# A change to a kernel

A Trainium2 kernel in raw Bass. Each change is traced through the code before it is run; then its result is given, and at the end why.

## The inputs

From the reference program:

~~~python
kernel_name = 'mk_conv_preact_d4_conv_nchw256_r4_baff97'
~~~

The reference program's inputs, by name, type and shape:

~~~text
x: float32 [32, 64, 28, 28]
L0_conv_fc1_w: float32 [16, 64]
L0_conv_fc2_w: float32 [256, 16]
L0_conv_fc2_b: float32 [256]
L0_conv_weight: float32 [4, 64, 64, 3, 3]
L1_conv_weight: float32 [64, 64, 3, 3]
L1_conv_w_scale: float32 [4]
L1_conv_ps_scale_p: float32 [4]
L1_conv_ps_scale_n: float32 [4]
L3_conv_w_proj: float32 [192, 64]
L3_conv_b_proj: float32 [192]
L3_conv_gn_w: float32 [64]
L3_conv_gn_b: float32 [64]
L3_conv_w_out: float32 [64, 64]
L3_conv_b_out: float32 [64]
~~~

## The kernel

This version passes the check below. Parts that the changes do not touch are left out, as marked.

~~~python
from contextlib import ExitStack
import numpy as np
import concourse.bass as bass
from concourse import mybir
B, C, H, W = 32, 64, 28, 28
T = H * W
NP = B // 2
HC = H // 2
CH = HC * W
BANK = 512
HID, KEXP = 16, 4
NG, GC = 4, 16
HP, WP = H + 2, W + 2
FLAT = HP * WP - 2
NH, DK = 4, 16
TT = 4 * W
NT = T // TT
NU = NT * NH
# ... lines 19 to 21 left out
MAGIC = 1.5 * 2.0**23
QN, QP, QW = -128.0, 127.0, 3.0
F32, BF16, F16 = mybir.dt.float32, mybir.dt.bfloat16, mybir.dt.float16
# ... lines 25 to 27 left out
FIELDS = [
    ("ident", 128), ("pair_mean", 128), ("fold", 64), ("dct", TT),
    ("fc1", 2 * HID), ("fc2", KEXP * 128), ("fc2_b", KEXP),
    ("l1_sw", NG), ("l1_sps", NG), ("l1_sign", 1),
    ("wq", 128), ("wk", 128), ("wv", 128), ("bq", 1), ("bk", 1), ("bv", 1),
    ("gn_w", 1), ("gn_b", 1), ("w_out", C), ("b_out", 1),
# ... lines 34 to 40 left out
W0_COLS = KEXP * C * 9
W1_ROWS = GC * 3 * 2
W1_COLS = NG * 3 * 128
ROWS_HM, ROWS_L, ROWS_ALL = DK * 6, DK * 7, DK * 7 + 2
def build(nc, x_in, params, w0_in, w1_in, out):
    ctx = ExitStack()
    with ctx:
        def sb(name, shape, dt=F32):
            return ctx.enter_context(nc.sbuf_tensor(name, shape, dt))
        def sem(name):
            return ctx.enter_context(nc.semaphore(name))
        x = sb("x", [128, NP, T])
        par = sb("par", [128, PARAMS])
        def P(name, rows=128):
            return par[0:rows, AT[name][0]:AT[name][1]]
# ... lines 56 to 58 left out
        magic = sb("magic", [128, 1])
# ... lines 60 to 72 left out
        cut = [0]
        def part(shape, dt=F32):
            n = int(np.prod(shape[1:])) * mybir.dt.size(dt) // 4
            a = arena[0:shape[0], cut[0]:cut[0] + n]
            cut[0] += n
            assert cut[0] <= ARENA, cut[0]
            if dt is not F32:
                a = a.bitcast(dt)
            names = " ".join("abcde"[:len(shape) - 1])
            if len(shape) > 2:
                a = a.rearrange(f"p ({names}) -> p {names}", **dict(zip("abcde", shape[1:])))
            return a
        w0 = part([128, KEXP, C * 9])
        agg = part([128, C * 9])
        aggd = part([128, 9, 2, C])
        convw = [part([128, 9, 128]) for _ in range(2)]
        pad0 = [part([128, HP, WP]) for _ in range(2)]
        pooled = part([128, NP])
        hid = part([2 * HID, NP])
        logit = part([128, NP, KEXP])
# ... lines 93 to 105 stand in the diff
        sps = part([128, NG])
        sps_rest = part([128, NG])
        sps_part = part([128, 3, NG], BF16)
# ... lines 109 to 125 stand in the diff
        k32 = part([128, T])
        rest = part([128, T])
        q_parts = part([128, 3, T], BF16)
        k_parts = part([128, 3, T], BF16)
        mx = [part([TT, 2, NU]) for _ in range(2)]
        mx_all = part([TT, NU])
        neg32 = part([NU, TT])
        negm = part([NU, 2, TT], BF16)
        heads = [part([128, T]) for _ in range(4)]
        den_packed = part([NH * DEN_ROWS, T // DEN_ROWS])
        den_row = part([NH, T])
        den = part([128, T])
        q_bias = part([128, 1])
# ... lines 139 to 145 stand in the diff
        def halves(a):
            return a.rearrange("p (c n) -> p c n", c=2)
        def xp(p):
            return x[:, bass.ds(p, 1), :].rearrange("p a t -> p (a t)")
        def col(a, p):
            return a[:, bass.ds(p, 1)]
        def lin(f, s0, i, per):
            return f(s0) if i is None else i * (f(s0 + per) - f(s0)) + f(s0)
        s_par = sem("s_par")
        s_w1 = sem("s_w1")
# ... lines 156 to 163 left out
        s_l0v = sem("s_l0v")
        s_l0t = sem("s_l0t")
        s_l0s = sem("s_l0s")
        s_agg = sem("s_agg")
        s_aggt = sem("s_aggt")
        s_convw = sem("s_convw")
# ... lines 170 to 175 stand in the diff
        s_split = sem("s_split")
        s_shift = [sem(f"s_shift{n}") for n in range(2)]
        s_psum1 = sem("s_psum1")
        s_round = sem("s_round")
        s_quant = sem("s_quant")
# ... lines 181 to 189 stand in the diff
        s_mrow = sem("s_mrow")
        s_s = sem("s_s")
        s_taken = sem("s_taken")
        s_pv = sem("s_pv")
        s_acc = sem("s_acc")
        s_packed = sem("s_packed")
# ... lines 196 to 205 left out
        s_passed = {e: sem(f"s_passed_{e}".replace(".", "_"))
                    for e in (nc.sync.engine, nc.gpsimd.engine, nc.vector.engine)}
        s_init = sem("s_init")
# ... lines 209 to 242 left out
        U_ACC0 = 2 * (NT - 1) + 3
# ... lines 244 to 272 left out
        def at_pair(p, i):
            return p if i is None else 2 * i + p
        def wait_apart(eng, semaphore, value):
            eng.wait_ge(semaphore, value)
            if not isinstance(value, int):
                eng.sem_inc(s_passed[eng.engine], 1)
        @block.sync
        def _(sp):
            sp.dma_start(par[:, :], params).then_inc(s_par, 16)
            x_dram = x_in.rearrange("(n i) c h w -> (i c) n (h w)", i=2)
            out_dram = out.rearrange("(n i) c h w -> (i c) n (h w)", i=2)
            for q in range(4):
                for i2 in range(2):
                    sp.dma_start(x[i2 * C:(i2 + 1) * C, 4 * q:4 * q + 4, :],
                                 x_in.rearrange("(n i) c h w -> i c n (h w)", i=2)[i2, :, 4 * q:4 * q + 4, :]
                                 ).then_inc(s_x[q], 16)
                if q == 0:
                    sp.dma_start(w0[:, :, :].rearrange("p k n -> p (k n)"), w0_in).then_inc(s_par, 16)
            sp.dma_start(w1_raw.rearrange("p g y n -> p (g y n)"), w1_in).then_inc(s_w1, 16)
            def shift_step(p, i):
                wait_apart(sp, s_split, lin(lambda q: q + 1, p, i, 2))
                for im in range(2):
                    if p >= 1:
# ... lines 296 to 302 stand in the diff
            pair_steps(shift_step, sp)
            def stack(im, s, i):
                to = (s + 3) % 4
                for h in range(NH):
                    r = im * C + h * DK
                    qp, kp = q_parts[r:r + DK, :, :], k_parts[r:r + DK, :, :]
                    for part in range(2):
                        rows = slice(part * 3 * DK, (part + 1) * 3 * DK)
                        sp.dma_start(qs[to][rows, h, :],
                                     qp[:, part:part + 1, :].to_broadcast([DK, 3, T])).then_inc(s_stack[im], 16)
                        sp.dma_start(ks[to][rows, h, :], kp[:, :, :]).then_inc(s_stack[im], 16)
                    sp.dma_start(qs[to][ROWS_HM:ROWS_L, h, :], qp[:, 2, :]).then_inc(s_stack[im], 16)
                    sp.dma_start(ks[to][ROWS_HM:ROWS_L, h, :], kp[:, 0, :]).then_inc(s_stack[im], 16)
            def minus_max(n, s, i):
                wait_apart(sp, s_negm, 1 if s < 0 else lin(lambda t: t + 2, s, i, 4))
# ... lines 318 to 324 stand in the diff
            minus_max(0, -1, None)
            sp.wait_ge(s_pool, 18)
            stack(0, -1, None)
            def l3_dma(s, i):
                if s + 1 < B:
                    minus_max((s + 1) % 4, s, i)
                if has_qk(s):
                    wait_apart(sp, s_pool, lin(lambda t: n_pool(t) + 9, s, i, 4))
                    if s >= 1:
                        wait_apart(sp, s_s, lin(lambda t: NU * t, s, i, 4))
                    stack(0, s, i)
                if has_v(s):
                    if s >= 1:
                        wait_apart(sp, s_s, lin(lambda t: NU * t, s, i, 4))
                    stack(1, s, i)
                if s % 2 == 1 and s >= 3:
                    p = (s - 3) // 2
                    wait_apart(sp, s_done, lin(lambda t: (t - 1) // 2, s, i, 4))
                    pr = p if i is None else 2 * i + p
                    sp.dma_start(out_dram[:, bass.ds(pr, 1), :].rearrange("c n t -> c (n t)"),
                                 xp(pr)).then_inc(s_out, 16)
            l3_steps(l3_dma, sp)
            sp.wait_ge(s_done, NP)
            sp.dma_start(out_dram[:, NP - 1, :], x[:, NP - 1, :]).then_inc(s_out, 16)
# ... lines 349 to 362 stand in the diff
                    if k == 0 and dma_done is not None:
                        for im in range(2):
                            wait_apart(pool, s_stack[im], dma_done)
                    nc.gpsimd.tensor_copy(to[:, 0, :], full[:, :]).then_inc(s_pool, 1)
                    pool.wait_ge(s_pool, n(4 * k + 1))
                    nc.gpsimd.tensor_tensor(rest[:, :], full[:, :], to[:, 0, :], ALU.subtract).then_inc(s_pool, 1)
# ... lines 369 to 371 left out
                    nc.gpsimd.tensor_copy(to[:, 1, :], rest[:, :]).then_inc(s_pool, 1)
                    pool.wait_ge(s_pool, n(4 * k + 3))
                    nc.gpsimd.tensor_tensor(to[:, 2, :], rest[:, :], to[:, 1, :], ALU.subtract).then_inc(s_pool, 1)
                    between[k + 1]()
                    wait_apart(pool, s_pool, n(4 * k + 4))
            def add_xs(p):
                nc.gpsimd.tensor_tensor(xp(p), xp(p), xs[:, :], ALU.add).then_inc(s_pool, 1)
# ... lines 379 to 390 left out
            def fan_out(n16, before):
# ... lines 392 to 394 left out
                src = den_row[:, :]
                (row, _), (step, cols) = list(src.ap)
                pool.dma_start(den[:, :], bass.AP(src.tensor, src.offset, [[row, NH], [0, 2 * DK], [step, cols]])
                               ).then_inc(s_den, 16)
            def divide(img, n16):
                a = heads[img % 4][:, :]
                pool.wait_ge(s_den, n16)
                nc.gpsimd.tensor_tensor(a, a, den[:, :], ALU.mult).then_inc(s_head, 1)
# ... lines 403 to 425 left out
            def out_step(n, k, p):
                wait_apart(pool, s_gate, k)
                nc.gpsimd.tensor_tensor(xp(p), xp(p), proj[:, :], ALU.add).then_inc(s_pool, 1)
                nc.gpsimd.tensor_tensor(gate[:, :], proj[:, :], gate[:, :], ALU.mult).then_inc(s_pool, 1)
                wait_apart(pool, s_pool, n(2))
                nc.gpsimd.tensor_tensor(xp(p), xp(p), gate[:, :], ALU.add).then_inc(s_done, 1)
# ... lines 432 to 438 left out
        def _(act):
# ... lines 440 to 445 left out
            def l0(p, i):
                act.wait_ge(s_aggt, lin(lambda q: q + 1, p, i, 2))
                if p >= 2:
                    act.wait_ge(s_conv, lin(lambda q: 2 * (q - 1), p, i, 2))
                nc.scalar.activation(convw[p % 2][:, :, :].rearrange("p (b t) n -> p b (t n)", b=3),
                                     ps[:, 0:3, 0:3 * 128], ACT.Copy).then_inc(s_convw, 1)
            pair_steps(l0, act)
# ... lines 453 to 463 stand in the diff
            def quantise(p, i):
                for u in range(2 * NG):
                    act.wait_ge(s_psum1, lin(lambda q: 8 * q + u + 1, p, i, 2))
                    if 8 * p + u >= 4:
                        act.wait_ge(s_quant, lin(lambda q: 8 * q + u - 3, p, i, 2))
# ... lines 469 to 486 stand in the diff
                act.wait_ge(s_s, n + 1)
                nc.scalar.activation(halves(q32), two(2 * place), ACT.Identity, bias=q_bias[:, 0:1],
                                     scale=DK**0.5).then_inc(s_taken, 1)
            def take_k(n, place):
                act.wait_ge(s_s, n + 1)
                nc.scalar.activation(halves(k32), two(2 * place), ACT.Identity, bias=P("bk"),
                                     scale=1.0).then_inc(s_taken, 1)
            def take_v(n, place, a, b):
                act.wait_ge(s_s, n + 1)
                for k, (t0, t1) in enumerate(((0, 4), (4, NT))):
                    src = ps[0:TT, 2 * place + k, 0:(t1 - t0) * 128].rearrange(
                        "p (t i h d) -> p i t h d", i=2, h=NH, d=DK)
                    for im, to in enumerate((a, b)):
                        last = nc.scalar.activation(to[:, t0:t1, :, 0:DK], src[:, im], ACT.Copy)
                last.then_inc(s_taken, 1)
            def take_mt(n, place, img):
# ... lines 503 to 505 left out
                nc.scalar.activation(neg32[:, :], ps[0:NU, 2 * place, 0:TT], ACT.Copy,
                                     scale=-1.0).then_inc(s_taken, 1)
            def take_out(n, place):
                act.wait_ge(s_s, n + 1)
                nc.scalar.activation(halves(proj), two(2 * place), ACT.Identity, bias=half_b_out[:, 0:1],
                                     scale=0.5).then_inc(s_taken, 1)
                act.wait_ge(s_taken, n + 1)
                nc.scalar.activation(gate[:, :], proj[:, :], ACT.Tanh).then_inc(s_gate, 1)
            def take_heads(img, c, pv):
# ... lines 515 to 521 stand in the diff
            take_mt(3, 1, 0)
            act.wait_ge(s_pool, 9)
            take_q(4, 0)
            take_k(5, 1)
            def l3(s, i):
                for what in ring(s):
                    n = lin(lambda t: at_ring(t, what), s, i, 4)
# ... lines 529 to 532 left out
                    elif what == "k":
                        take_k(n, place)
                    elif what == "v":
                        take_v(n, place, vs[(s + 2) % 4], vs[(s + 3) % 4])
                    elif what == "mt":
                        take_mt(n, place, lin(lambda t: t + 1, s, i, 4))
                    elif what == "out":
# ... lines 540 to 542 left out
                    else:
# ... lines 544 to 547 left out
                        nc.scalar.activation(probs[w % 2][:, 2 * pair:2 * pair + 2, :],
                                             two(2 * place, rows=slice(0, TT)), ACT.Exp).then_inc(s_taken, 1)
                        if what == 1 and s >= 1:
                            take_heads(s - 1, 1, lin(lambda t: NW * t, s, i, 4))
                        if what == U_ACC0:
                            take_heads(s, 0, lin(lambda t: NW * t + NT, s, i, 4))
# ... lines 554 to 559 left out
        def _(pe):
            def group_stats(layer, bank=7):
                pe.wait_ge(s_stat, 2 * layer + 1)
                nc.tensor.matmul(ps[:, bank, 0:NP], P("pair_mean"), chan[:, :],
                                 start=True, stop=True).then_inc(s_gmean, 1)
                pe.wait_ge(s_stat, 2 * layer + 2)
                nc.tensor.matmul(ps[:, bank, NP:2 * NP], P("pair_mean"), tot[:, :],
# ... lines 567 to 570 left out
            nc.tensor.matmul(ps[0:2 * HID, 6, 0:NP], P("fc1"), pooled[:, :], start=True, stop=True).then_inc(s_l0t, 1)
            pe.wait_ge(s_l0v, 2)
            for k in range(KEXP):
                last = nc.tensor.matmul(ps[:, 5, k * NP:(k + 1) * NP],
                                        P("fc2", 2 * HID)[:, k * 128:(k + 1) * 128],
                                        hid[:, :], start=True, stop=True)
            last.then_inc(s_l0t, 1)
            def l0_transpose(p, i):
# ... lines 579 to 581 left out
                for t in range(9):
                    last = nc.tensor.transpose(ps[:, t // 3, (t % 3) * 128:(t % 3 + 1) * 128],
                                               aggd[:, t, :, :].rearrange("p a b -> p (a b)"), P("ident"))
                last.then_inc(s_aggt, 1)
            def l0(p, i):
# ... lines 587 to 590 left out
                for c in range(2):
                    bank = 3 + 2 * (p % 2) + c
                    if p >= 2:
                        pe.wait_ge(s_added, lin(lambda q: 2 * (q - 2) + c + 1, p, i, 2))
                    for t in range(9):
                        y, z = t // 3 + c * HC, t % 3
                        last = nc.tensor.matmul(ps[:, bank, 0:CH], convw[p % 2][:, t, :],
                                                pad0[p % 2][:, y:y + HC, z:z + W],
                                                start=(t == 0), stop=(t == 8))
                    last.then_inc(s_conv, 1)
                    if c == 0 and p + 1 < NP:
# ... lines 602 to 608 stand in the diff
                    for g in range(NG):
                        u = NG * im + g
                        if 8 * p + u >= 2:
                            pe.wait_ge(s_round, lin(lambda q: 8 * q + u - 1, p, i, 2))
                        for c in range(2):
                            for y in range(3):
                                at = (y + c * HC) * WP
                                rhs = shifted[im][:, g, at:at + HC * WP].rearrange(
                                    "p (y x) -> p y x", x=WP)[:, :, 0:W]
                                last = nc.tensor.matmul(ps[:, 2 * (u % 2) + c, 0:CH], w1[:, g, y, :], rhs,
                                                        start=(y == 0), stop=(y == 2))
                        last.then_inc(s_psum1, 1)
            def l1_sum(p, i):
                bank = 4 + 2 * (p % 2)
                pe.wait_ge(s_quant, lin(lambda q: 8 * (q + 1), p, i, 2))
                if p >= 2:
                    pe.wait_ge(s_sumx, lin(lambda q: q - 1, p, i, 2))
                for c in range(2):
                    for n in range(3 * NG):
                        g, k = n // 3, n % 3
                        for im in range(2):
                            last = nc.tensor.matmul(
                                ps[im * C:(im + 1) * C, bank + c, 0:CH], sdiag[:, k, g, :],
                                quant[2 * (p % 2) + im][:, g, c * CH:(c + 1) * CH],
                                start=(n == 0), stop=(n == 3 * NG - 1))
                last.then_inc(s_sum, 1)
            def l1(p, i):
                l1_conv(p, i)
                if p >= 1:
                    l1_sum(p - 1, i)
# ... lines 639 to 676 stand in the diff
                last = nc.tensor.matmul(ps[im * C:(im + 1) * C, 6, 0:1], P("w_out"), P("bv"), start=True, stop=True)
            last.then_inc(s_gmean, 1)
            def max_unit(img, v, u, m, between=lambda: None, after_short=False):
                h, it = divmod(v, NT)
                for c in range(2):
                    k = 2 * u + c
                    if k >= MAX_BANKS:
                        pe.wait_ge(s_mf, 2 * m + (c + 1 - MAX_BANKS))
                    elif k < 2 and not (isinstance(m, int) and m == 0):
                        pe.wait_ge(s_mf, 2 * m + (0 if after_short else c - 1))
                    nc.tensor.matmul(ps[0:TT, BANK_MAX + k % MAX_BANKS, 0:CH],
                                     qs[img % 4][0:ROWS_L, h, it * TT:(it + 1) * TT],
                                     ks[img % 4][0:ROWS_L, h, c * CH:(c + 1) * CH], start=True, stop=True
# ... lines 690 to 692 left out
            def max_t(place):
                nc.tensor.transpose(ps[0:NU, 2 * place, 0:TT], mx_all[:, :],
                                    P("ident", TT)[:, 0:TT]).then_inc(s_s, 1)
            def qk_product(name, place):
                for c in range(2):
                    last = nc.tensor.matmul(ps[:, 2 * place + c, 0:CH], P(name), xs[:, c * CH:(c + 1) * CH],
                                            start=True, stop=True)
                last.then_inc(s_s, 1)
            def v_product(place):
                for t in range(NT):
                    last = nc.tensor.matmul(ps[0:TT, 2 * place + t // 4, (t % 4) * 128:(t % 4 + 1) * 128],
                                            xs[:, t * TT:(t + 1) * TT], P("wv"), start=True, stop=True)
                last.then_inc(s_s, 1)
            def out_product(place, img):
                for c in range(2):
                    for im in range(2):
                        last = nc.tensor.matmul(ps[im * C:(im + 1) * C, 2 * place + c, 0:CH], P("w_out"),
                                                heads[(img + im) % 4][:, c * CH:(c + 1) * CH], start=True, stop=True)
                last.then_inc(s_s, 1)
            def scores(s, u, place):
                w, pair = divmod(u, 2)
                c, jt = divmod(w, NT)
                for j in range(2):
                    h = 2 * pair + j
                    last = nc.tensor.matmul(
                        ps[0:TT, 2 * place + j, 0:CH], ks[s % 4][0:ROWS_ALL, h, jt * TT:(jt + 1) * TT],
                        qs[s % 4][0:ROWS_ALL, h, c * CH:(c + 1) * CH], start=True, stop=True)
                last.then_inc(s_s, 1)
            def weigh(s, w):
                jt = w % NT
                for h in range(NH):
                    last = nc.tensor.matmul(ps[32 * h:32 * h + 32, BANK_ACC, 0:CH], vs[s % 4][:, jt, h, :],
                                            probs[w % 2][:, h, :], start=(jt == 0), stop=(jt == NT - 1),
# ... lines 726 to 747 left out
            def l3(s, i):
                def weigh_now(u):
# ... lines 750 to 752 left out
                    elif w is not None and w >= 0:
                        if w == 0 and s >= 1 or w == NT:
                            pe.wait_ge(s_acc, lin(lambda t: 2 * t + w // NT, s, i, 4))
                        weigh(s, w)
                for what in ring(s):
# ... lines 758 to 769 left out
                    elif what == "v":
                        v_product(place)
                    elif what == "mt":
                        max_t(place)
                    elif what == "out":
# ... lines 775 to 792 left out
        def _(dve):
            v = nc.vector
            chain = [0, 0, None]
            def link(ins, apart=False):
                chain[0] += 1
                ins.then_inc(s_dve, 1)
                n = chain[0]
                n = n if chain[2] is None else chain[2] * chain[1] + n
                if apart:
                    wait_apart(dve, s_dve, n)
                else:
                    dve.wait_ge(s_dve, n)
            def stats(p):
# ... lines 806 to 809 left out
                link(v.tensor_scalar(mv[:, bass.ds(p, 1), :].rearrange("p a b -> p (a b)"), mv_pair[:, :],
                                     1.0, None, ALU.mult))
            def group_stats(layer, mean, var, gm, gr, bank=7):
                v.tensor_copy(chan[:, :], mean).then_inc(s_stat, 1)
                dve.wait_ge(s_gmean, 2 * layer + 1)
                link(v.tensor_copy(gm[:, :], ps[:, bank, 0:NP]))
                link(v.tensor_tensor(dev[:, :], mean, gm[:, :], ALU.subtract))
                link(v.tensor_tensor(tot[:, :], dev[:, :], dev[:, :], ALU.mult))
                v.tensor_tensor(tot[:, :], tot[:, :], var, ALU.add).then_inc(s_stat, 1)
                dve.wait_ge(s_gmean, 2 * layer + 2)
                v.tensor_scalar(tot[:, :], ps[:, bank, NP:2 * NP], EPS, None, ALU.add).then_inc(s_var, 1)
                dve.wait_ge(s_root, layer + 1)
                link(v.reciprocal(tmp[:, :], root[:, :]))
                link(v.tensor_tensor(tmp[:, :], tmp[:, :], tot[:, :], ALU.mult))
                link(v.tensor_tensor(tmp[:, :], tmp[:, :], root[:, :], ALU.add))
                link(v.tensor_scalar(tmp[:, :], tmp[:, :], 0.5, None, ALU.mult))
                link(v.reciprocal(gr[:, :], tmp[:, :]))
            def normalise(to, p, like=None):
                src = xp(p) if like is None else like(xp(p))
                return v.tensor_scalar(to, src, col(gmean, p), col(grstd, p), ALU.subtract, ALU.mult)
            def looped(step, eng_range, links):
                first, rounds, size = eng_range
                start, chain[1] = chain[0], links
                with dve.Fori(0, rounds) as i:
                    chain[2] = i
                    for j in range(size):
                        step(first + j, i)
                    assert chain[0] - start == links, chain[0] - start
                chain[0], chain[2] = start + links * rounds, None
            v.memset(aggd[:, :, :, :], 0.0).then_inc(s_init, 1)
            for b in pad0:
                last = v.memset(b[:, :, :], 0.0)
            last.then_inc(s_init, 1)
            dve.wait_ge(s_init, 2)
            for p in range(NP):
                if p % 4 == 0:
# ... lines 846 to 851 stand in the diff
            v.tensor_scalar(hid[:, :], ps[0:2 * HID, 6, 0:NP], 0.0, None, ALU.max).then_inc(s_l0v, 1)
            dve.wait_ge(s_l0t, 2)
            for k in range(KEXP):
                last = v.tensor_scalar(logit[:, :, k], ps[:, 5, k * NP:(k + 1) * NP], P("fc2_b")[:, k:k + 1],
                                       1.0 / HID**0.5, ALU.add, ALU.mult)
            link(last)
            link(v.tensor_reduce(lmax[:, :], logit[:, :, :], AX.X, ALU.max))
            v.tensor_tensor(logit[:, :, :], logit[:, :, :],
                            lmax[:, :].unsqueeze(2).to_broadcast([128, NP, KEXP]), ALU.subtract).then_inc(s_l0v, 1)
            dve.wait_ge(s_l0s, 1)
            link(v.tensor_reduce(lmax[:, :], prob[:, :, :], AX.X, ALU.add))
            link(v.reciprocal(lmax[:, :], lmax[:, :]))
            link(v.tensor_tensor(prob[:, :, :], prob[:, :, :],
                                 lmax[:, :].unsqueeze(2).to_broadcast([128, NP, KEXP]), ALU.mult))
            def mix(p, i):
                pr = at_pair(p, i)
                def weight(k):
                    return prob[:, bass.ds(pr, 1), k]
                if p >= 1:
                    dve.wait_ge(s_agg, lin(lambda q: q, p, i, 2))
                link(v.tensor_scalar(agg[:, :], w0[:, 0, :], weight(0), None, ALU.mult))
                for k in (1, 2):
                    link(v.scalar_tensor_tensor(agg[:, :], w0[:, k, :], weight(k), agg[:, :], ALU.mult, ALU.add))
                if p >= 1:
                    dve.wait_ge(s_aggt, lin(lambda q: q, p, i, 2))
                for im in range(2):
                    r = slice(im * C, (im + 1) * C)
                    last = v.scalar_tensor_tensor(
                        aggd[r, :, im, :].rearrange("p t c -> p c t"),
                        w0[r, 3, :].rearrange("p (c t) -> p c t", t=9), prob[r, bass.ds(pr, 1), 3],
                        agg[r, :].rearrange("p (c t) -> p c t", t=9), ALU.mult, ALU.add)
                last.then_inc(s_agg, 1)
            def pad(p, i):
                if p >= 2:
                    dve.wait_ge(s_conv, lin(lambda q: 2 * (q - 1), p, i, 2))
                normalise(pad0[p % 2][:, 1:1 + H, 1:1 + W], at_pair(p, i),
                          lambda a: a.rearrange("p (y x) -> p y x", y=H)).then_inc(s_pad, 1)
# ... lines 889 to 892 left out
            def l0(p, i):
                for c in range(2):
                    dve.wait_ge(s_conv, lin(lambda q: 2 * q + c + 1, p, i, 2))
                    xc = halves(xp(at_pair(p, i)))[:, c, :]
                    last = v.tensor_tensor(xc, xc, ps[:, 3 + 2 * (p % 2) + c, 0:CH], ALU.add)
                    last.then_inc(s_added, 1)
                wait_apart(dve, s_added, lin(lambda q: 2 * q + 2, p, i, 2))
                stats(at_pair(p, i))
                if p + 2 < NP:
                    mix(p + 2, i)
                    pad(p + 2, i)
            for p in range(4):
                l0(p, None)
            looped(l0, PAIR_LOOP, 2 * 6)
# ... lines 907 to 935 stand in the diff
                normalise(xn1[:, :], at_pair(p, i)).then_inc(s_xn1, 1)
            def l1(p, i):
                norm1(p, i)
                if p >= 1:
                    clip_sums(p - 1, i)
                if p >= 2:
                    add_sums(p - 2, i)
            def clip_sums(p, i):
                if p >= 2:
                    dve.wait_ge(s_sum, lin(lambda q: q - 1, p, i, 2))
                for u in range(2 * NG):
                    dve.wait_ge(s_round, lin(lambda q: 8 * q + u + 1, p, i, 2))
                    link(v.tensor_scalar(capped[:, :], rounded[u % 4][:, :], MAGIC, QP, ALU.subtract, ALU.min))
                    v.tensor_scalar(quant[2 * (p % 2) + u // NG][:, u % NG, :], capped[:, :], QN, None,
                                    ALU.max).then_inc(s_quant, 1)
                    dve.wait_ge(s_quant, lin(lambda q: 8 * q + u + 1, p, i, 2))
            def add_sums(p, i):
                pr = at_pair(p, i)
                dve.wait_ge(s_sum, lin(lambda q: q + 1, p, i, 2))
                v.tensor_tensor(halves(xp(pr)), halves(xp(pr)), two(4 + 2 * (p % 2)), ALU.add).then_inc(s_sumx, 1)
                wait_apart(dve, s_sumx, lin(lambda q: q + 1, p, i, 2))
                stats(pr)
            for p in range(4):
                l1(p, None)
            looped(l1, PAIR_LOOP, 2 * (3 + 2 * NG))
            for p in (NP - 2, NP - 1):
                l1(p, None)
            clip_sums(NP - 1, None)
            add_sums(NP - 2, None)
            add_sums(NP - 1, None)
# ... lines 966 to 995 stand in the diff
            link(v.tensor_tensor(rstd1[:, :], rstd1[:, :], mv[:, :, 1], ALU.mult))
            group_stats(4, mean1[:, :], rstd1[:, :], shift3, scale3)
            link(v.tensor_scalar(scale3[:, :], scale3[:, :], P("gn_w"), None, ALU.mult))
            link(v.tensor_tensor(shift3[:, :], shift3[:, :], scale3[:, :], ALU.mult))
            link(v.tensor_scalar(shift3[:, :], shift3[:, :], -1.0, P("gn_b"), ALU.mult, ALU.add))
            link(v.tensor_tensor(scale3[:, :], scale3[:, :], grstd[:, :], ALU.mult))
            link(v.tensor_tensor(tot[:, :], gmean[:, :], scale3[:, :], ALU.mult))
            link(v.tensor_tensor(shift3[:, :], shift3[:, :], tot[:, :], ALU.subtract))
# ... lines 1004 to 1015 stand in the diff
                for c in range(2):
                    dve.wait_ge(s_m, 2 * m + (c + 1))
                    scores = ps[0:TT, BANK_MAX + (2 * u + c) % MAX_BANKS, 0:CH]
                    nc.vector.tensor_reduce(mx[img % 2][:, c, v:v + 1], scores, AX.X, ALU.max).then_inc(s_mf, 1)
            def join_max(img, m):
                wait_apart(dve, s_mf, 2 * m)
                v.tensor_tensor(mx_all[:, :], mx[img % 2][:, 0, :], mx[img % 2][:, 1, :], ALU.max).then_inc(s_mx, 1)
            def split_max(n):
                dve.wait_ge(s_taken, n)
                link(v.tensor_copy(negm[:, 0, :], neg32[:, :]))
                v.tensor_tensor(negm[:, 1, :], neg32[:, :], negm[:, 0, :], ALU.subtract).then_inc(s_negm, 1)
            def reciprocals(n16):
                dve.wait_ge(s_packed, n16)
                v.reciprocal(den_packed[:, :], den_packed[:, :]).then_inc(s_recip, 1)
# ... lines 1030 to 1065 left out
def pack(a):
# ... lines 1067 to 1075 left out
    put("ident", np.eye(128, dtype=f))
    put("pair_mean", np.kron(np.eye(64, dtype=f), np.full((2, 2), 0.5, f)))
    put("fold", np.tile(np.eye(64, dtype=f), (2, 1)))
    n = W
# ... lines 1080 to 1082 left out
    put("dct", np.kron(np.eye(4, dtype=f), d.T), slice(0, TT))
    put("fc1", diag2(a["L0_conv_fc1_w"].T))
    fc2 = a["L0_conv_fc2_w"].reshape(KEXP, C, HID)
    put("fc2", np.concatenate([diag2(fc2[k].T) for k in range(KEXP)], 1), slice(0, 2 * HID))
    put("fc2_b", np.tile(a["L0_conv_fc2_b"].reshape(KEXP, C).T, (2, 1)))
    put("l1_sw", np.broadcast_to(a["L1_conv_w_scale"], (128, NG)))
    put("l1_sps", a["L1_conv_ps_scale_p"], slice(0, 64))
    put("l1_sps", a["L1_conv_ps_scale_n"], slice(64, 128))
    put("l1_sign", 1.0, slice(0, 64))
    put("l1_sign", -1.0, slice(64, 128))
    w = a["L3_conv_w_proj"].reshape(NH, 3, DK, C)
    b = a["L3_conv_b_proj"].reshape(NH, 3, DK)
    for k, name in enumerate(("wq", "wk", "wv")):
        put(name, diag2(w[:, k].reshape(C, C).T))
    put("bq", np.tile(b[:, 0].reshape(C), 2)[:, None])
    put("bk", np.tile(b[:, 1].reshape(C), 2)[:, None])
# ... lines 1099 to 1103 left out
    wo = np.zeros((NH, 2 * DK, C), f)
    wo[:, :DK] = a["L3_conv_w_out"].T.reshape(NH, DK, C)
    put("w_out", wo.reshape(128, C))
    put("b_out", np.tile(a["L3_conv_b_out"], 2)[:, None])
    w0 = a["L0_conv_weight"].transpose(1, 0, 2, 3, 4).reshape(C, W0_COLS)
    w0 = np.ascontiguousarray(np.tile(w0, (2, 1)))
    w1 = a["L1_conv_weight"].reshape(C, NG, GC, 3, 3).transpose(2, 4, 1, 3, 0)
    w1 = np.broadcast_to(w1[None, :, :, :, :, None, :], (2, GC, 3, NG, 3, 2, C))
    return par, w0, np.ascontiguousarray(w1).reshape(W1_ROWS, W1_COLS)
def kernel(**inputs):
# ... lines 1114 to 1116 left out
    par, w0, w1 = pack(a)
    arrays = {"x_in": a["x"], "par_in": par, "w0_in": w0, "w1_in": w1}
# ... lines 1119 to 1121 left out
    args.append(nc.dram_tensor("out", (B, C, H, W), F32, kind="ExternalOutput").ap())
# ... lines 1123 to 1125 left out
~~~

## The check

Each version is built for the chip and then run in the instruction-level simulator with its race detector on. The run must end, and the outputs must be finite and agree with the reference within bounds. A version can fail by a data race, a semaphore race, a deadlock, NaN or inf, wrong values, a read of memory that it has not written, or a refusal by the build. The simulator fills memory that was never written with NaN and refuses most reads of bytes that still belong to an earlier tile.

## Change 1, to the kernel above

~~~diff
--- before.py
+++ after.py
@@ -93,13 +93,10 @@
         lmax = part([128, NP])
         prob = part([128, NP, KEXP])
         w1_raw = part([W1_ROWS, NG, 3, 128])
-        end0 = cut[0]
-        cut[0] = 0
-        split1 = part([128, 2, HP * WP], F16)
+        split1 = [part([128, 2, HP * WP], F16) for _ in range(2)]
         shifted = [part([W1_ROWS, NG, HP * WP], F16) for _ in range(2)]
         xn1 = part([128, T])
         rounded = [part([128, T]) for _ in range(4)]
-        cut[0] = end0
         w1 = part([W1_ROWS, NG, 3, 128], F16)
         inv_sw = part([128, NG])
         ratio = part([128, NG])
@@ -109,17 +106,11 @@
         sdiag = part([128, 3, NG, C], BF16)
         capped = part([128, T], BF16)
         quant = [part([128, NG, T], BF16) for _ in range(4)]
-        end1 = cut[0]
-        cut[0] = 0
-        xn2 = [part([128, T]) for _ in range(2)]
-        x_t = [part([TT, NT, 128]) for _ in range(2)]
-        row_dct = [part([128, T]) for _ in range(2)]
-        row_t = [part([TT, NT, 128]) for _ in range(2)]
-        end2 = cut[0]
         cut[0] = 0
         qs = [part([128, NH, T], BF16) for _ in range(4)]
         ks = [part([128, NH, T], BF16) for _ in range(4)]
         vs = [part([TT, NT, NH, 2 * DK]) for _ in range(4)]
+        behind_vs = cut[0]
         probs = [part([TT, NH, CH]) for _ in range(2)]
         xs = part([128, T])
         q32 = part([128, T])
@@ -139,7 +130,11 @@
         half_b_out = part([128, 1])
         proj = part([128, T])
         gate = part([128, T])
-        end3 = cut[0]
+        cut[0] = behind_vs
+        xn2 = [part([128, T]) for _ in range(2)]
+        x_t = [part([TT, NT, 128]) for _ in range(2)]
+        row_dct = [part([128, T]) for _ in range(2)]
+        row_t = [part([TT, NT, 128]) for _ in range(2)]
         ps = ctx.enter_context(nc.psum_tensor("ps", [128, 8, BANK], F32))
         def two(bank, cols=CH, rows=slice(0, 128)):
             return ps[rows, bank:bank + 2, 0:cols]
@@ -170,6 +165,8 @@
         s_pad = sem("s_pad")
         s_conv = sem("s_conv")
         s_added = sem("s_added")
+        s_scales = sem("s_scales")
+        s_prep = sem("s_prep")
         s_w1q = sem("s_w1q")
         s_xn1 = sem("s_xn1")
         s_hi = sem("s_hi")
@@ -181,9 +178,10 @@
         s_sum = sem("s_sum")
         s_sumx = sem("s_sumx")
         s_xn2 = sem("s_xn2")
-        s_t2 = sem("s_t2")
-        s_e2 = sem("s_e2")
-        s_v2 = sem("s_v2")
+        s_t2 = [sem(f"s_t2_{k}") for k in range(4)]
+        s_e2 = {k: sem(f"s_e2_{k}") for k in (0, 2)}
+        s_v2 = {k: sem(f"s_v2_{k}") for k in (1, 3)}
+        s_ones = sem("s_ones")
         s_xs = sem("s_xs")
         s_pool = sem("s_pool")
         s_stack = [sem(f"s_stack{n}") for n in range(2)]
@@ -296,7 +294,7 @@
                         wait_apart(sp, s_psum1, lin(lambda q: 8 * (q - 1) + 4 * im + 4, p, i, 2))
                     for g in range(NG):
                         for k in range(2):
-                            src = split1[im * C + g * GC:im * C + (g + 1) * GC, k, :]
+                            src = split1[p % 2][im * C + g * GC:im * C + (g + 1) * GC, k, :]
                             over = bass.AP(src.tensor, src.offset, [list(src.ap)[0], [1, 3], [1, FLAT]])
                             sp.dma_start(shifted[im][k * 3 * GC:(k + 1) * 3 * GC, g, 0:FLAT],
                                          over).then_inc(s_shift[im], 16)
@@ -318,7 +316,7 @@
                 for k in range(2):
                     sp.dma_start(qs[n % 4][ROWS_L + k:ROWS_L + k + 1, :, :].rearrange("p h t -> p (h t)"),
                                  negm[:, k, :]).then_inc(s_mrow, 16)
-            sp.wait_ge(s_init, 4)
+            sp.wait_ge(s_ones, 1)
             sp.wait_ge(s_pool, 9)
             stack(0, -3, None)
             stack(1, -2, None)
@@ -349,14 +347,40 @@
             sp.wait_ge(s_out, 16 * NP)
         @block.gpsimd
         def _(pool):
+            chain = [0]
+            def link(ins):
+                chain[0] += 1
+                ins.then_inc(s_prep, 1)
+                pool.wait_ge(s_prep, chain[0])
+            pool.wait_ge(s_w1, 16)
+            pool.wait_ge(s_scales, 1)
+            for a in split1:
+                last = nc.gpsimd.memset(a[:, :, :], 0.0)
+            link(last)
+            for g in range(NG):
+                for sign, n0 in ((1.0, 0), (-1.0, 64)):
+                    a = w1_raw[:, g, :, n0:n0 + 64]
+                    last = nc.gpsimd.tensor_scalar(a, a, sign, 0.0, ALU.mult, ALU.max)
+                link(last)
+                a = w1_raw[:, g, :, :]
+                link(nc.gpsimd.tensor_scalar(a, a, inv_sw[0:W1_ROWS, g:g + 1], QW, ALU.mult, ALU.min))
+                link(nc.gpsimd.tensor_scalar(w1[:, g, :, :], a, MAGIC, MAGIC, ALU.add, ALU.subtract))
+            nc.gpsimd.memset(magic[:, :], MAGIC).then_inc(s_w1q, 1)
             def low(p, i):
                 pool.wait_ge(s_hi, lin(lambda q: q + 1, p, i, 2))
                 nc.gpsimd.tensor_tensor(
-                    split1[:, 1, :].rearrange("p (y x) -> p y x", y=HP)[:, 1:1 + H, 1:1 + W],
+                    split1[p % 2][:, 1, :].rearrange("p (y x) -> p y x", y=HP)[:, 1:1 + H, 1:1 + W],
                     xn1[:, :].rearrange("p (y x) -> p y x", y=H),
-                    split1[:, 0, :].rearrange("p (y x) -> p y x", y=HP)[:, 1:1 + H, 1:1 + W],
+                    split1[p % 2][:, 0, :].rearrange("p (y x) -> p y x", y=HP)[:, 1:1 + H, 1:1 + W],
                     ALU.subtract).then_inc(s_split, 1)
             pair_steps(low, pool)
+            pool.wait_ge(s_sumx, NP)
+            for k in ks:
+                last = nc.gpsimd.memset(k[96:128, :, :], 1.0)
+            link(last)
+            for a in vs:
+                last = nc.gpsimd.memset(a[:, :, :, :], 1.0)
+            last.then_inc(s_ones, 1)
             def split(n, k0, dma_done, between=(lambda: None,) * 3):
                 for k, (full, to) in enumerate(((q32, q_parts), (k32, k_parts))):
                     wait_apart(pool, s_taken, k0(k))
@@ -453,11 +477,11 @@
             roots(1)
             def l1(p, i):
                 act.wait_ge(s_xn1, lin(lambda q: q + 1, p, i, 2))
-                if p >= 1:
+                if p >= 2:
                     for n in range(2):
-                        act.wait_ge(s_shift[n], lin(lambda q: 32 * NG * q, p, i, 2))
+                        act.wait_ge(s_shift[n], lin(lambda q: 32 * NG * (q - 1), p, i, 2))
                 nc.scalar.activation(
-                    split1[:, 0, :].rearrange("p (y x) -> p y x", y=HP)[:, 1:1 + H, 1:1 + W],
+                    split1[p % 2][:, 0, :].rearrange("p (y x) -> p y x", y=HP)[:, 1:1 + H, 1:1 + W],
                     xn1[:, :].rearrange("p (y x) -> p y x", y=H), ACT.Copy).then_inc(s_hi, 1)
                 if p >= 1:
                     quantise(p - 1, i)
@@ -469,18 +493,22 @@
                     nc.scalar.activation(halves(rounded[u % 4]), two(2 * (u % 2)), ACT.Identity,
                                          bias=magic[:, 0:1], scale=ratio[:, u % NG:u % NG + 1]
                                          ).then_inc(s_round, 1)
-            act.wait_ge(s_w1q, 2)
+            act.wait_ge(s_w1q, 1)
             pair_steps(l1, act)
             quantise(NP - 1, None)
             roots(2)
+            def copy2(k, to, q, p, i):
+                act.wait_ge(s_t2[k], lin(lambda r: r + q - p + 1, p, i, 2))
+                for b, (t0, t1) in enumerate(((0, 4), (4, NT))):
+                    nc.scalar.activation(
+                        to[q % 2][:, t0:t1, :].rearrange("p t n -> p (t n)"),
+                        ps[0:TT, 2 * k + b, 0:(t1 - t0) * 128], ACT.Copy).then_inc(s_e2[k], 1)
             def l2(p, i):
-                for k, to in ((0, x_t), (2, row_t)):
-                    act.wait_ge(s_t2, lin(lambda q: 4 * q + k + 1, p, i, 2))
-                    for b, (t0, t1) in enumerate(((0, 4), (4, NT))):
-                        nc.scalar.activation(
-                            to[p % 2][:, t0:t1, :].rearrange("p t n -> p (t n)"),
-                            ps[0:TT, 4 * (k // 2) + b, 0:(t1 - t0) * 128], ACT.Copy).then_inc(s_e2, 1)
+                copy2(0, x_t, p, p, i)
+                if p >= 1:
+                    copy2(2, row_t, p - 1, p, i)
             pair_steps(l2, act)
+            copy2(2, row_t, NP - 1, NP, None)
             roots(3)
             roots(4)
             def take_q(n, place):
@@ -515,7 +543,8 @@
                 act.wait_ge(s_pv, pv)
                 nc.scalar.activation(heads[img % 4][:, c * CH:(c + 1) * CH], ps[:, BANK_ACC, 0:CH],
                                      ACT.Copy).then_inc(s_acc, 1)
-            act.wait_ge(s_init, 4)
+            act.wait_ge(s_ones, 1)
+            act.wait_ge(s_init, 3)
             take_q(0, 0)
             take_k(1, 1)
             take_v(2, 0, vs[0], vs[1])
@@ -602,7 +631,7 @@
                         l0_transpose(p + 1, i)
             pair_steps(l0, pe)
             group_stats(1)
-            pe.wait_ge(s_w1q, 2)
+            pe.wait_ge(s_w1q, 1)
             def l1_conv(p, i):
                 for im in range(2):
                     pe.wait_ge(s_shift[im], lin(lambda q: 32 * NG * (q + 1), p, i, 2))
@@ -639,38 +668,46 @@
             pair_steps(l1, pe)
             l1_sum(NP - 1, None)
             group_stats(2)
+            def step2(k, q, p, i):
+                def at(n, m=1):
+                    return lin(lambda r: m * (r + q - p) + n, p, i, 2)
+                b = q % 2
+                if k == 0:
+                    pe.wait_ge(s_xn2, at(1))
+                    if q >= 1:
+                        pe.wait_ge(s_e2[0], at(0, 2))
+                elif k == 1:
+                    pe.wait_ge(s_e2[0], at(2, 2))
+                    if q >= 1:
+                        pe.wait_ge(s_v2[1], at(0, 2))
+                elif k == 2:
+                    pe.wait_ge(s_v2[1], at(2, 2))
+                    if q >= 1:
+                        pe.wait_ge(s_e2[2], at(0, 2))
+                else:
+                    pe.wait_ge(s_e2[2], at(2, 2))
+                    if q >= 1:
+                        pe.wait_ge(s_v2[3], at(0, 2))
+                for t in range(NT):
+                    bank, n = 2 * k + t // 4, t % 4
+                    if k % 2 == 0:
+                        src = (xn2 if k == 0 else row_dct)[b][:, t * TT:(t + 1) * TT]
+                        last = nc.tensor.transpose(ps[0:TT, bank, n * 128:(n + 1) * 128], src, P("ident"))
+                    else:
+                        src = (x_t if k == 1 else row_t)[b][:, t, :]
+                        last = nc.tensor.matmul(ps[:, bank, n * TT:(n + 1) * TT], src, P("dct", TT),
+                                                start=True, stop=True)
+                last.then_inc(s_t2[k], 1)
             def l2(p, i):
-                q2 = p % 2
-                pe.wait_ge(s_xn2, lin(lambda q: q + 1, p, i, 2))
+                step2(0, p, p, i)
                 if p >= 1:
-                    pe.wait_ge(s_e2, lin(lambda q: 4 * (q - 1) + 2, p, i, 2))
-                for t in range(NT):
-                    last = nc.tensor.transpose(ps[0:TT, t // 4, (t % 4) * 128:(t % 4 + 1) * 128],
-                                               xn2[q2][:, t * TT:(t + 1) * TT], P("ident"))
-                last.then_inc(s_t2, 1)
-                pe.wait_ge(s_e2, lin(lambda q: 4 * q + 2, p, i, 2))
+                    step2(2, p - 1, p, i)
+                step2(1, p, p, i)
                 if p >= 1:
-                    pe.wait_ge(s_v2, lin(lambda q: 4 * (q - 1) + 2, p, i, 2))
-                for t in range(NT):
-                    last = nc.tensor.matmul(ps[:, 2 + t // 4, (t % 4) * TT:(t % 4 + 1) * TT],
-                                            x_t[q2][:, t, :], P("dct", TT), start=True, stop=True)
-                last.then_inc(s_t2, 1)
-                pe.wait_ge(s_v2, lin(lambda q: 4 * q + 2, p, i, 2))
-                if p >= 1:
-                    pe.wait_ge(s_e2, lin(lambda q: 4 * (q - 1) + 4, p, i, 2))
-                for t in range(NT):
-                    last = nc.tensor.transpose(
-                        ps[0:TT, 4 + t // 4, (t % 4) * 128:(t % 4 + 1) * 128],
-                        row_dct[q2][:, t * TT:(t + 1) * TT], P("ident"))
-                last.then_inc(s_t2, 1)
-                pe.wait_ge(s_e2, lin(lambda q: 4 * q + 4, p, i, 2))
-                if p >= 1:
-                    pe.wait_ge(s_v2, lin(lambda q: 4 * (q - 1) + 4, p, i, 2))
-                for t in range(NT):
-                    last = nc.tensor.matmul(ps[:, 6 + t // 4, (t % 4) * TT:(t % 4 + 1) * TT],
-                                            row_t[q2][:, t, :], P("dct", TT), start=True, stop=True)
-                last.then_inc(s_t2, 1)
+                    step2(3, p - 1, p, i)
             pair_steps(l2, pe)
+            step2(2, NP - 1, NP, None)
+            step2(3, NP - 1, NP, None)
             group_stats(3)
             group_stats(4)
             for im in range(2):
@@ -846,6 +883,17 @@
                     dve.wait_ge(s_x[p // 4], 32)
                 stats(p)
             dve.wait_ge(s_par, 32)
+            link(v.reciprocal(ratio[:, :], P("l1_sps")))
+            v.reciprocal(inv_sw[:, :], P("l1_sw")).then_inc(s_scales, 1)
+            link(v.tensor_tensor(ratio[:, :], ratio[:, :], P("l1_sw"), ALU.mult))
+            link(v.tensor_scalar(sps[:, :], P("l1_sps"), P("l1_sign"), None, ALU.mult))
+            for k in range(3):
+                link(v.tensor_copy(sps_part[:, k, :], sps[:, :]))
+                link(v.tensor_tensor(sps[:, :], sps[:, :], sps_part[:, k, :], ALU.subtract))
+                link(v.tensor_copy(sps_rest[:, :], sps_part[:, k, :]))
+                for g in range(NG):
+                    last = v.tensor_scalar(sdiag[:, k, g, :], P("fold"), sps_rest[:, g:g + 1], None, ALU.mult)
+                link(last)
             group_stats(0, mv[:, :, 0], mv[:, :, 1], gmean, grstd)
             v.tensor_tensor(pooled[:, :], dev[:, :], grstd[:, :], ALU.mult).then_inc(s_l0v, 1)
             dve.wait_ge(s_l0t, 1)
@@ -907,29 +955,6 @@
             for p in (NP - 2, NP - 1):
                 l0(p, None)
             group_stats(1, mv[:, :, 0], mv[:, :, 1], gmean, grstd)
-            dve.wait_ge(s_w1, 16)
-            link(v.reciprocal(inv_sw[:, :], P("l1_sw")))
-            for g in range(NG):
-                for sign, n0 in ((1.0, 0), (-1.0, 64)):
-                    a = w1_raw[:, g, :, n0:n0 + 64]
-                    last = v.tensor_scalar(a, a, sign, 0.0, ALU.mult, ALU.max)
-                link(last)
-                a = w1_raw[:, g, :, :]
-                link(v.tensor_scalar(a, a, inv_sw[0:W1_ROWS, g:g + 1], QW, ALU.mult, ALU.min))
-                last = v.tensor_scalar(w1[:, g, :, :], a, MAGIC, MAGIC, ALU.add, ALU.subtract)
-            link(last)
-            link(v.reciprocal(ratio[:, :], P("l1_sps")))
-            link(v.tensor_tensor(ratio[:, :], ratio[:, :], P("l1_sw"), ALU.mult))
-            link(v.tensor_scalar(sps[:, :], P("l1_sps"), P("l1_sign"), None, ALU.mult))
-            for k in range(3):
-                link(v.tensor_copy(sps_part[:, k, :], sps[:, :]))
-                link(v.tensor_tensor(sps[:, :], sps[:, :], sps_part[:, k, :], ALU.subtract))
-                link(v.tensor_copy(sps_rest[:, :], sps_part[:, k, :]))
-                for g in range(NG):
-                    last = v.tensor_scalar(sdiag[:, k, g, :], P("fold"), sps_rest[:, g:g + 1], None, ALU.mult)
-                link(last)
-            v.memset(magic[:, :], MAGIC).then_inc(s_w1q, 1)
-            v.memset(split1[:, :, :], 0.0).then_inc(s_w1q, 1)
             def norm1(p, i):
                 if p >= 1:
                     dve.wait_ge(s_split, lin(lambda q: q, p, i, 2))
@@ -966,30 +991,37 @@
             group_stats(2, mv[:, :, 0], mv[:, :, 1], gmean, grstd)
             def norm2(p, i):
                 if p >= 2:
-                    dve.wait_ge(s_t2, lin(lambda q: 4 * (q - 2) + 1, p, i, 2))
+                    dve.wait_ge(s_t2[0], lin(lambda q: q - 1, p, i, 2))
                 normalise(xn2[p % 2][:, :], at_pair(p, i)).then_inc(s_xn2, 1)
-            def l2(p, i):
-                pr = at_pair(p, i)
-                dve.wait_ge(s_t2, lin(lambda q: 4 * q + 2, p, i, 2))
+            def rows2(p, i):
+                dve.wait_ge(s_t2[1], lin(lambda q: q + 1, p, i, 2))
+                if p >= 2:
+                    dve.wait_ge(s_t2[2], lin(lambda q: q - 1, p, i, 2))
                 for b, (t0, t1) in enumerate(((0, 4), (4, NT))):
                     v.tensor_copy(
                         row_dct[p % 2].rearrange("p (v y) -> p y v", y=H)[:, 4 * t0:4 * t1, :],
-                        ps[:, 2 + b, 0:(t1 - t0) * TT].rearrange("p (y v) -> p y v", v=W)).then_inc(s_v2, 1)
-                if p + 1 < NP:
-                    norm2(p + 1, i)
-                dve.wait_ge(s_t2, lin(lambda q: 4 * q + 4, p, i, 2))
+                        ps[:, 2 + b, 0:(t1 - t0) * TT].rearrange("p (y v) -> p y v", v=W)).then_inc(s_v2[1], 1)
+            def add2(pr, q, p, i):
+                dve.wait_ge(s_t2[3], lin(lambda r: r + q - p + 1, p, i, 2))
                 for b, (t0, t1) in enumerate(((0, 4), (4, NT))):
                     xc = xp(pr).rearrange("p (k v) -> p v k", v=W)[:, 4 * t0:4 * t1, :]
                     v.tensor_tensor(xc, xc, ps[:, 6 + b, 0:(t1 - t0) * TT].rearrange("p (v k) -> p v k", k=H),
-                                    ALU.add).then_inc(s_v2, 1)
-                wait_apart(dve, s_v2, lin(lambda q: 4 * q + 4, p, i, 2))
+                                    ALU.add).then_inc(s_v2[3], 1)
+                wait_apart(dve, s_v2[3], lin(lambda r: 2 * (r + q - p + 1), p, i, 2))
                 stats(pr)
+            def l2(p, i):
+                if p + 1 < NP:
+                    norm2(p + 1, i)
+                rows2(p, i)
+                if p >= 1:
+                    add2(at_pair(p, i) - 1, p - 1, p, i)
             norm2(0, None)
             for p in range(4):
                 l2(p, None)
             looped(l2, PAIR_LOOP, 2 * 3)
             for p in (NP - 2, NP - 1):
                 l2(p, None)
+            add2(NP - 1, NP - 1, NP, None)
             group_stats(3, mv[:, :, 0], mv[:, :, 1], gmean, grstd)
             link(v.tensor_tensor(mean1[:, :], dev[:, :], grstd[:, :], ALU.mult))
             link(v.tensor_tensor(rstd1[:, :], grstd[:, :], grstd[:, :], ALU.mult))
@@ -1004,12 +1036,7 @@
             v.tensor_scalar(q_bias[:, :], P("bq"), DK**0.5, None, ALU.mult)
             dve.wait_ge(s_gmean, 11)
             v.tensor_scalar(half_b_out[:, :], ps[:, 6, 0:1], P("b_out"), 0.5, ALU.add, ALU.mult).then_inc(s_init, 1)
-            for k in ks:
-                v.memset(k[96:128, :, :], 1.0)
-            for a in vs:
-                last = v.memset(a[:, :, :, :], 1.0)
-            last.then_inc(s_init, 1)
-            dve.wait_ge(s_init, 4)
+            dve.wait_ge(s_init, 3)
             def tokens(p):
                 v.tensor_scalar(xs[:, :], xp(p), col(scale3, p), col(shift3, p), ALU.mult, ALU.add).then_inc(s_xs, 1)
             def take_max(img, v, u, m):
~~~

### Trace

1. Hunks, in order.
- Arena: layer 0 and layer 1 parts become consecutive, `split1` becomes a list of two, and the layer 2 parts move to `behind_vs`.
- Semaphores: `s_scales`, `s_prep`, `s_ones` are new. `s_t2` becomes four, `s_e2` two, `s_v2` two.
- SP: reads `split1[p % 2]` and waits on `s_ones` instead of `s_init` 4.
- Pool: prepares `w1`, `magic` and the `split1` zeros, and later the ones of `ks` and `vs`.
- ACT: the `s_shift` wait lags two pairs, `s_w1q` is 1, layer 2 uses `copy2`, and `s_ones` plus `s_init` 3 precede layer 3.
- PE: `s_w1q` is 1, and `step2` is skewed over pairs on banks 0-7.
- DVE: the scales move ahead of `group_stats(0)`, the old preparation is removed, `rows2`/`add2` are new, the ones are removed, and `s_init` is 3.

2. Arena in 4-byte words.
- Layer 0: `w0` 0-2304, `agg` to 2880, `aggd` to 4032, `convw` to 6336, `pad0` to 8136, small parts to 8312, `w1_raw` to 9848.
- Layer 1: `split1` to 11648, `shifted` to 15248, `xn1` to 16032, `rounded` to 19168, `w1` to 19936, scales and `sps` to 19958, `sdiag` to 20342, `capped` to 20734, `quant` to 27006.
- Layer 3: `qs` 0-6272, `ks` to 12544, `vs` to 16128. The remainder up to `gate` exceeds 31000 words and already met `assert cut[0] <= ARENA`.
- Layer 2: `xn2` 16128-17696, `x_t` to 19488, `row_dct` to 21056, `row_t` to 22848.
Both 27006 and 22848 are below the unchanged layer 3 extent, so space closes.

3. Pool preparation runs during layer 0. `w1_raw` is filled by a DMA that increments `s_w1`, and Pool waits for 16. `inv_sw` is written by DVE with `then_inc(s_scales, 1)`, and Pool waits for 1. DVE read `par` after `s_par` 32. Each dependent Pool step sits behind `link`. The two sign instructions touch columns 0:64 and 64:128; only the second carries the increment. Each Q7 core serves its own partitions and moves on only after its own share, so completion of the second on all cores covers the first. The operands are all SBUF. F16 `w1` and `magic` are complete when `s_w1q` becomes 1, because the steps before it are linked and `magic` carries the increment.

4. Does ACT see `ratio`, and PE `sdiag`? `s_w1q` does not cover them, since Pool waited only for `inv_sw`. ACT reads `ratio` in `quantise(0)`, which follows `act.wait_ge(s_xn1, 2)`. DVE increments that after the linked product into `ratio`. PE reads `sdiag` after `s_quant` 8, also a later DVE increment. Both are ordered.

5. `split1` double buffer. ACT at pair p writes slot p%2 after `s_shift[n]` reaches 128*(p-1): p=2 needs 128, p=4 needs 384, p=15 needs 1792. Each shift step adds 4*2*16 = 128 per image, so this means shifts 0..p-2. Can increments of shift p-1 fill the count, as the Trainium skill's DMA page warns for two DMAs on one semaphore? SP issues shift p-1 for image `im` only after `s_psum1` reaches 8(p-2)+4im+4. PE gives that after its own wait `s_shift[im]` >= 128*(p-1). The batches of one image never overlap, so the count is exact. Pool's `low(p)` follows `s_hi` p+1 and so inherits the slot release. The borders of both slots are zeroed before `s_w1q`. `xn1` is rewritten only after `s_split` p, which itself follows `s_hi` p.

6. Ones in `ks[96:128]` and `vs`, words 6272-16128. They cover `pad0`, `w1_raw`, `split1`, `shifted`, `xn1` and 96 words of `rounded[0]`. Pool first waits `s_sumx` 16. That is `add_sums(15)`, after `s_sum` 16, after `s_quant` 128 and all convolutions. It implies every shift DMA landed and was read, all of `low`, and all rounding. Layer 2 buffers start at 16128, exactly the end of `vs`, so nothing is shared while layer 2 runs. Consumers: SP waits `s_ones` before `stack`, ACT waits `s_ones` before `take_v`. PE gets the `ks` rows 112-113 through the stack DMAs issued behind SP's wait. Only the last `vs` memset increments; by the core argument of step 3 it covers the other three.

7. Layer 2 over layer 1 bytes. `norm2(0)` on DVE overwrites `rounded`, whose last reader was a linked DVE instruction. `x_t` is written by ACT only after PE answered `s_xn2`. Among what `row_dct` covers, part of `w1`, `sdiag` and part of `quant` were all last read by PE before `s_sum` 16, which DVE waited for. `row_t` covers `quant` and comes later still. The later `xs` and `q32` over `x_t` and `row_dct` follow `group_stats(3)` and `(4)`.

8. Layer 2 trips.
- p=0: DVE `norm2(0)`, `norm2(1)`. PE step 0 needs `s_xn2` 1. ACT makes `s_e2[0]` 2. PE step 1 makes `s_t2[1]` 1. `rows2(0)` makes `s_v2[1]` 2.
- p=1: step 0 needs `s_xn2` 2 and `s_e2[0]` 2. Step 2 of pair 0 needs `s_v2[1]` 2. ACT copies `x_t[1]`, then `row_t[0]`. Step 1 needs `s_e2[0]` 4 and `s_v2[1]` 2. Step 3 of pair 0 needs `s_e2[2]` 2. DVE `norm2(2)` needs `s_t2[0]` 1, `rows2(1)` needs `s_t2[1]` 2, `add2` of pair 0 needs `s_t2[3]` 1. No cycle appears.
- p=4, i=2 (pair 8): `at(2, 2)` for pair 8 is 4*2+10 = 18 = 2*8+2. `copy2(2)` of pair 7 waits 4+2*2 = 8. `at_pair(p, i) - 1` is 7. All agree.
- Tail: `step2(2, 15, 16, None)` needs `s_v2[1]` 32 and `s_e2[2]` 30. `copy2(2, row_t, 15, 16, None)` waits 16, `add2` waits `s_t2[3]` 16 and `s_v2[3]` 32. Sixteen trips and the tail's own calls supply them.

9. Layer 2 slots. `row_dct[p%2]` waits `s_t2[2]` >= p-1, meaning pair p-2 was transposed. `xn2[p%2]` waits `s_t2[0]` >= p-1. Is `x_t[q%2]` free without an explicit wait? ACT waits `s_t2[0]` q+1; PE issues step 0 of q after step 1 of q-2, and the Trainium skill's TensorE page says matmuls complete in program order. `row_t` closes alike: step 2 of q follows step 3 of q-2.

10. PSUM banks. Step k owns banks 2k and 2k+1. Rewrites wait `s_e2[0]` 2q, `s_v2[1]` 2q, `s_e2[2]` 2q, `s_v2[3]` 2q, each the full evacuation of pair q-1. Bank 7 for `group_stats(3)` comes after DVE finished `add2` of pair 15, since PE waits `s_stat`. The bank 7 reads of `group_stats(2)` are finished before `norm2(0)`.

11. Loop links: one `stats` per trip is three, so `2 * 3` holds. Nothing in `norm2` or `rows2` links. The early scale links are outside any loop and counted by `chain`.

12. `s_init` now totals 3: `aggd`, `pad0`, `half_b_out`. `q_bias` precedes `half_b_out` on DVE, and ACT waits 3. The printed waits on 4 are all replaced; whether a left-out line waits on 4 is not shown.

13. Weighing: no fault was found. The riskiest new access is ACT's write of `split1[p % 2]` with shift p-1 possibly in flight. It closes through SP's `wait_apart(sp, s_psum1, ...)` behind PE's `s_shift` wait. Next is the ones memset during layer 2, closed by `pool.wait_ge(s_sumx, NP)` and `cut[0] = behind_vs`. The forecast is a pass.

Verdict before the run: it passes the check (chance of passing: 88 in 100).

### Result

The version passed the check.

## Why change 1 passed

A near version failed with a data race:

~~~text
RaceCondition: Serialization hazard (Pool instruction with Q7 core 0 writing SBUF partitions 96-111 then Pool instruction with Q7 core 6 writing SBUF partitions 96-111): the earlier instruction is Pool instruction #44 and engine Pool is only synchronized with Pool instructions through #40 when the current instruction issues; two Q7 cores both reading, or both writing, the same 16 SBUF partitions at the same time can corrupt data and hang the Pool engine (seen on trn2 hardware). Make the Pool engine wait for the earlier instruction's completion before it issues the current one.
Earlier instruction:
[cut]
~~~

From that version to this one:

~~~diff
--- before.py
+++ after.py
@@ -377,5 +377,6 @@
             pool.wait_ge(s_sumx, NP)
             for k in ks:
-                nc.gpsimd.memset(k[96:128, :, :], 1.0)
+                last = nc.gpsimd.memset(k[96:128, :, :], 1.0)
+            link(last)
             for a in vs:
                 last = nc.gpsimd.memset(a[:, :, :, :], 1.0)
~~~

The riskiest place is the ones block that moves from DVE to Pool. `nc.gpsimd.memset(k[96:128, :, :], 1.0)` starts at partition 96. The settled rule counts Q7 cores from the operand's start, so core 0 writes partitions 96-111 and core 1 writes 112-127. The next `nc.gpsimd.memset(a[:, :, :, :], 1.0)` on `vs` starts at partition 0 and has `TT` = 112 rows, so core 6 writes partitions 96-111.

The two memsets share no bytes: `ks` ends at word 12544, where `vs` begins. The message forbids the overlap anyway, because two cores may write the same 16 partitions at once. The GPSIMD page adds that consecutive Pool instructions are no barrier between cores.

`link(last)` after the `ks` loop makes Pool wait for the last `ks` memset. The three before it use the same cores in the same order, so it covers them. The near version lacks exactly this line. Its message names core 0, then core 6, on partitions 96-111, with Pool synchronized only through #40; #44 is likely the last of the four `ks` memsets. Before the change DVE did this work, so no Q7 core took part.

On the other side, `pool.wait_ge(s_sumx, NP)` orders the `ks` memsets after `low`, whose operands start at partition 0.

On a chip. No chip run of this version is shown, and a pass in the simulator leaves that open.

The trace in hindsight. The forecast was right, but no step closed the place the near version broke. Step 6 checked bytes and consumers of the ones block and never mentioned `link(last)` between the `ks` and `vs` memsets. Step 3's "Each Q7 core serves its own partitions" is false as a general statement: at start 96, core 0 writes partitions 96-111, which core 6 writes at start 0. It does hold for the step 3 operands and among the `vs` memsets, all at start 0. Step 13 closes the ones memset with `s_sumx` and `cut[0] = behind_vs`, which leaves the core hazard open. Step 6 is also loose in two places. Its list of what the ones cover leaves out the last 64 words of `convw` and the small layer 0 parts. The stack DMAs write `ks` rows 0-111, so rows 112-113 come from the memset and the DMAs only carry the order. The word totals and semaphore counts recompute. Step 11 rests on partly left-out `stats`; step 12 left a possible hidden wait on 4 open, and the pass settles both for the simulator.

To carry over. When memsets move from DVE to Pool, work out which Q7 core touches which 16 partitions from each operand's start, and require a completion wait between neighbouring Pool instructions with different starts, even where they share no bytes.
